# Token embedding, local attention, then full attention beside a top-two expert mixture

A Trainium2 kernel in raw Bass, and a series of changes to it. Each change is traced through the code, then its result is given.

For each of four batch rows the kernel gathers embeddings into `h`, runs windowed attention with an output projection into `h2`, and then adds full attention and a gated mixture of eight experts into `y`. Each engine runs its own instruction stream inside one block, with a prologue, a `Fori` loop over three rows and a last row; work for row `b + 1` is interleaved with row `b`. Queries and keys are split into three bf16 parts, written to `scratch` in DRAM and read back stacked in `QS` and `KS`, so that one matmul sums the part products. Scores for the maxima go through the two `SC` banks, attention scores and expert products through the four `ST` banks, and `OB` and `X` hold outputs, biases and turned tiles. Order across engines is made by hand-placed counting semaphores; most waits inside a row use thresholds `at(b, per_batch, k)`, which grow with the row.

## The inputs

The reference program's inputs, by name, type and shape:

~~~text
x: int32 [4, 512]
L0_tok_W: float32 [50257, 256]
L0_attn_Wq: float32 [256, 256]
L0_attn_bq: float32 [256]
L0_attn_Wk: float32 [256, 256]
L0_attn_bk: float32 [256]
L0_attn_Wv: float32 [256, 256]
L0_attn_bv: float32 [256]
L0_attn_Wo: float32 [256, 256]
L0_attn_bo: float32 [256]
L0_ffn_W_qkv: float32 [256, 768]
L0_ffn_b_qkv: float32 [768]
L0_ffn_W_gate: float32 [256, 8]
L0_ffn_b_gate: float32 [8]
L0_ffn_W_experts: float32 [8, 256, 256]
L0_ffn_b_experts: float32 [8, 256]
~~~

## The kernel

This version passes the check below. Parts that the changes do not touch are left out, as marked.

~~~python
from contextlib import ExitStack
import numpy as np
import concourse.bass as bass
from concourse import mybir
F32 = mybir.dt.float32
BF16 = mybir.dt.bfloat16
I32 = mybir.dt.int32
U32 = mybir.dt.uint32
ALU = mybir.AluOpType
ACT = mybir.ActivationFunctionType
AX = mybir.AxisListType
P = 128
B = 4
T = 512
NT = T // P
D = 256
NC = D // P
H = 16
HD = D // H
G = 4
GH = H // G
E = 8
TOP_K = 2
PARTS = 3
K_OF_Q = (3, 2, 1)
NB = sum(K_OF_Q)
SHIFT_ROW = NB * HD
KROWS = SHIFT_ROW + 2
VW = 32
UNITS = G * NT
LEAD = (7, 6)
EPS = 1e-5
NEG = -1.0e38
SCALE = float(HD) ** -0.5
TWO_ONES = float(np.array([0x3F803F80], np.uint32).view(np.float32)[0])
LOCAL, FULL = 0, 1
SMAX_TILES = (2, 4)
EXPS = (1, 2)
PAIRS = NT * E // 4
BESIDE = [0, 0, 4, 4, 4, 4, 4, 4, 0]
BIAS_PAIR = 2
FIRST_SHIFT = 2
def at(b, per_batch, k):
    return b * per_batch + k
def expert_bank(s):
    return 2 * (s // E) + s % 2, s % E // 2, s % 4
def ahead_of(kind, b, u, more):
    head = u + LEAD[kind]
    if head < H:
        return [(kind, b, SMAX_TILES[kind] * head + i) for i in range(SMAX_TILES[kind])]
    if kind == FULL and more:
        first, end = (-(-SMAX_TILES[LOCAL] * LEAD[LOCAL] * (head - H + j) // LEAD[FULL]) for j in (0, 1))
        return [(LOCAL, b + 1, k) for k in range(first, end)]
    return []
def tower(nc, x, tok_w, wq, bq, wk, bk, wv, bv, wo, bo, wqkv, bqkv, wg, bg, wexp, bexp, out):
    with ExitStack() as ctx:
        def sb(name, shape, dt=F32):
            return ctx.enter_context(nc.sbuf_tensor(name, shape, dt))
        def sem(name):
            return ctx.enter_context(nc.semaphore(name))
        def both(name):
            return [sem(f"local_{name}"), sem(f"full_{name}")]
        ids = sb("ids", [P, B * NT], I32)
        h = sb("h", [P, B * NT, D])
# ... lines 65 to 82 left out
        QS = [sb(f"QS{k}", [P, H, T], BF16) for k in (0, 1)]
        KS = [sb(f"KS{k}", [P, H, T], BF16) for k in (0, 1)]
        VS = [sb(f"VS{k}", [P, NT, H, VW]) for k in (0, 1)]
        prob = sb("prob", [P, 2, GH, T])
        OT = sb("OT", [P, T])
        AO = xn[FULL]
        AOT = xT[FULL]
        AF = sb("AF", [P, NT, GH * HD])
# ... lines 91 to 117 left out
        SC = [ctx.enter_context(nc.psum_tensor(f"SC{i}", [P, T], F32)) for i in (0, 1)]
        ST = ctx.enter_context(nc.psum_tensor("ST", [P, 4, T], F32))
        OB = ctx.enter_context(nc.psum_tensor("OB", [P, T], F32))
        X = ctx.enter_context(nc.psum_tensor("X", [P, T], F32))
# ... lines 122 to 125 left out
        scratch = [nc.dram_tensor(f"scratch{k}", [4, HD, PARTS, 8, T], BF16).ap() for k in (0, 1)]
# ... lines 127 to 149 left out
        s_written = both("parts_written")
        s_stacked = [both("stacked_low"), both("stacked_high")]
        s_sc_ps = both("row_scores")
        s_max = both("maxima")
        s_sh1 = both("shift_first_part")
        s_sh = both("shift")
# ... lines 156 to 164 left out
        s_norm = both("group_normalised")
        s_hb = sem("bo_added")
        s_ao_ps = sem("AO_turned")
        s_ao = sem("AOT")
        s_wo_ps = sem("projected")
        s_h2 = sem("h2")
        s_gate_ps = sem("gate_in_psum")
        s_gs = sem("gate_steps")
        s_gexp = sem("gate_exp")
        s_comb = sem("comb")
        s_comb_ps = sem("comb_turned")
        s_combT = sem("combT")
        s_eb_ps = sem("expert_bias_in_psum")
        s_yb = sem("biases_added")
        s_moe_ps = sem("expert_in_psum")
        s_moe = sem("expert_added")
        s_yadd = sem("attention_added")
        s_out = sem("output_written")
        GATE_STEPS = 9
        QK_LOADS, OTHER_LOADS = 9, 12
        STACK_LOADS = 16 * 2 * PARTS
        block = ctx.enter_context(nc.Block())
        @block.sync
        def _(sp):
            sp.dma_start(ids[:, :], x).then_inc(s_ids, 16)
            for dst, src in ((w_q, wq), (w_k, wk), (w_v, wv)):
                sp.dma_start(dst[:, :, :], src.rearrange("(c p) n -> p c n", p=P)).then_inc(s_w, 16)
            for j, src in enumerate((bq, bk)):
                for c in range(NC):
                    sp.dma_start(qk_bias[LOCAL][:, j, c:c + 1], src[c * P:(c + 1) * P].unsqueeze(1)).then_inc(s_w, 16)
            for dst, src in ((v_bias[LOCAL], bv), (o_bias, bo)):
                sp.dma_start(dst[:, :], src.rearrange("(a n) -> a n", a=1).to_broadcast([P, D])).then_inc(s_w, 16)
            sp.dma_start(w_o[:, :, :], wo.rearrange("(c p) n -> p c n", p=P)).then_inc(s_w2, 16)
            sp.dma_start(w_qkv[:, :, :], wqkv.rearrange("(c p) n -> p c n", p=P)).then_inc(s_w2, 16)
            sp.dma_start(w_gate[:, :, :], wg.rearrange("(c p) n -> p c n", p=P)).then_inc(s_w2, 16)
            for c in range(NC):
                sp.dma_start(w_exp[:, c, :, :], wexp[:, c * P:(c + 1) * P, :].rearrange("e p n -> p e n"))\
                    .then_inc(s_w2, 16)
            for j in range(2):
                for c in range(NC):
                    sp.dma_start(qk_bias[FULL][:, j, c:c + 1], bqkv[j * D + c * P:j * D + (c + 1) * P].unsqueeze(1))\
                        .then_inc(s_w2, 16)
            sp.dma_start(v_bias[FULL][:, :], bqkv[2 * D:3 * D].rearrange("(a n) -> a n", a=1).to_broadcast([P, D]))\
                .then_inc(s_w2, 16)
            sp.dma_start(gate_bias[:, :], bg.rearrange("(a n) -> a n", a=1).to_broadcast([P, E])).then_inc(s_w2, 16)
            sp.dma_start(exp_bias[:, :], bexp).then_inc(s_w2, 16)
            def stack(kind, b, m):
                for i in (2 * m, 2 * m + 1):
                    for a, s_part in enumerate((s_part1, s_part2, s_part3)):
                        sp.wait_ge(s_part[kind], at(b, 4, i + 1))
                        sp.dma_start(scratch[kind][i, :, a].rearrange("r n t -> n r t"), parts[kind][:, i, a, :])\
                            .then_inc(s_written[kind], 16)
                sp.wait_ge(s_written[kind], at(b, 64 * PARTS, 32 * PARTS * (m + 1)))
                heads, at_row = slice(8 * m, 8 * (m + 1)), 0
                for a, n in enumerate(K_OF_Q):
# ... lines 220 to 222 left out
                    for dst, src in ((QS, q[:, a:a + 1].to_broadcast([HD, n, 8 * T])), (KS, k[:, 0:n])):
                        sp.dma_start(dst[kind][rows, heads, :].rearrange("r n t -> r (n t)"), src)\
                            .then_inc(s_stacked[m][kind], 16)
            def shift_rows(kind, b, g):
                sp.wait_ge(s_shT[kind], at(b, G, g + 1))
                for j in range(2):
                    sp.dma_start(QS[kind][SHIFT_ROW + j:SHIFT_ROW + j + 1, g * GH:(g + 1) * GH, :],
                                 shiftT[kind][j * GH:(j + 1) * GH, :]).then_inc(s_shrow[kind], 16)
            out_v = out.rearrange("b (w p) d -> b p w d", p=P)
            def row(b, more):
                for g in range(1, G):
                    shift_rows(LOCAL, b, g)
                if more:
                    stack(LOCAL, b + 1, 0)
                for m in range(NC):
                    stack(FULL, b, m)
                if more:
                    stack(LOCAL, b + 1, 1)
                for g in range(G):
                    shift_rows(FULL, b, g)
                if more:
                    shift_rows(LOCAL, b + 1, 0)
                sp.wait_ge(s_yadd, at(b, G, G))
                sp.dma_start(out_v[b], y[:, :, :]).then_inc(s_out, 16)
            for m in range(NC):
                stack(LOCAL, 0, m)
            shift_rows(LOCAL, 0, 0)
            with sp.Fori(0, B - 1) as b:
                row(b, True)
            row(B - 1, False)
            for kind in (LOCAL, FULL):
                sp.wait_ge(s_written[kind], at(B, 64 * PARTS, 0))
            sp.wait_ge(s_out, at(B, 16, 1))
        @block.gpsimd
        def _(pool):
            pool.memset(minus_half[:, :], -0.5).then_inc(s_zero, 1)
            pool.memset(eps[:, :], EPS).then_inc(s_zero, 1)
            pool.memset(ident[:, :], 0.0).then_inc(s_zero, 1)
            pool.memset(ident_bf[:, :], 0.0).then_inc(s_zero, 1)
            pool.memset(mask_q[:, :], 0.0).then_inc(s_zero, 1)
            pool.memset(mask_k[:, :], 0.0).then_inc(s_zero, 1)
            pool.memset(before[:, :, :], 1.0).then_inc(s_zero, 1)
            def gather(t):
                pool.indirect_dma_start(
                    h[:, t, :], None, tok_w,
                    bass.IndirectOffsetOnAxis(ap=ids[:, t:t + 1].bitcast(U32), axis=0),
                ).then_inc(s_first if t < NT else s_gather, 16)
            pool.wait_ge(s_ids, 16)
            for t in range(NT):
                gather(t)
            pool.wait_ge(s_zero, 7)
            for m in (ident, ident_bf):
                pool.affine_select(out=m[:, :], in_=m[:, :], compare_op=ALU.not_equal, fill=1.0, base=0,
                                   pattern=[[-1, P]], channel_multiplier=1).then_inc(s_const, 1)
            pool.affine_select(out=mask_q[:, :], in_=mask_q[:, :], compare_op=ALU.is_ge, fill=NEG, base=0,
                               pattern=[[-1, P]], channel_multiplier=1).then_inc(s_const, 1)
            pool.affine_select(out=mask_k[:, :], in_=mask_k[:, :], compare_op=ALU.is_ge, fill=NEG, base=0,
                               pattern=[[1, P]], channel_multiplier=-1).then_inc(s_const, 1)
            pool.affine_select(out=before[:, :, :], in_=before[:, :, :], compare_op=ALU.is_gt, fill=0.0,
                               base=0, pattern=[[1, E], [-1, E]], channel_multiplier=0).then_inc(s_const, 1)
            def inv_std(kind, b):
                pool.wait_ge(s_mv[kind], at(b, 2, 2))
                pool.tensor_tensor(var_eps[:, :], var[kind][:, :], eps[:, :], ALU.add)\
                    .then_inc(s_eps[kind], 1)
                pool.wait_ge(s_eps[kind], at(b, 1, 1))
                pool.tensor_tensor(rstd[kind][:, :], var_eps[:, :], minus_half[:, :], ALU.pow)\
                    .then_inc(s_rstd[kind], 1)
            def third_part(kind, b, i):
                pool.wait_ge(s_part2[kind], at(b, 4, i + 1))
                pool.tensor_tensor(parts[kind][:, i, 2, :], rest[kind][:, i % 2, :], parts[kind][:, i, 1, :],
                                   ALU.subtract).then_inc(s_part3[kind], 1)
            def add_bo(b):
                pool.wait_ge(s_xn[LOCAL], at(b, NT, NT))
                for t in range(NT):
                    pool.tensor_tensor(h[:, b * NT + t, :], h[:, b * NT + t, :], o_bias[:, :], ALU.add)\
                        .then_inc(s_hb, 1)
            def row(b, more):
                if more:
                    inv_std(LOCAL, b + 1)
                    for i in (0, 1):
                        third_part(LOCAL, b + 1, i)
                inv_std(FULL, b)
                if more:
                    for i in (2, 3):
                        third_part(LOCAL, b + 1, i)
                for i in range(4):
                    third_part(FULL, b, i)
                if more:
                    add_bo(b + 1)
                for g in range(G):
                    pool.wait_ge(s_norm[FULL], at(b, G, g + 1))
                    pool.wait_ge(s_moe, at(b, NT * E, NT * E))
                    part = y[:, :, g * GH * HD:(g + 1) * GH * HD]
                    pool.tensor_tensor(part, part, AF[:, :, :], ALU.add).then_inc(s_yadd, 1)
            inv_std(LOCAL, 0)
            for i in range(4):
                third_part(LOCAL, 0, i)
            pool.wait_ge(s_w, 16 * QK_LOADS)
            add_bo(0)
            pool.wait_ge(s_stacked[1][LOCAL], STACK_LOADS)
            for t in range(NT, B * NT):
                gather(t)
            with pool.Fori(0, B - 1) as b:
                row(b, True)
            row(B - 1, False)
        @block.scalar
        def _(act):
            def first_part(kind, b, i):
                act.wait_ge(s_qk_ps[kind], at(b, 4, i + 1))
                act.activation(parts[kind][:, i, 0, :], qk_bank[kind][i], ACT.Identity,
                               bias=qk_bias[kind][:, i % 2, i // 2:i // 2 + 1]).then_inc(s_part1[kind], 1)
            def second_part(kind, b, i):
                act.wait_ge(s_rest[kind], at(b, 4, i + 1))
                act.copy(parts[kind][:, i, 1, :], rest[kind][:, i % 2, :]).then_inc(s_part2[kind], 1)
            def copy_AO(b, c):
                act.wait_ge(s_ao_ps, at(b, NC, c + 1))
                act.copy(AOT[:, c, :], ST[:, c, :]).then_inc(s_ao, 1)
# ... lines 340 to 344 left out
            def copy_OT(kind, b, g):
                act.wait_ge(s_pv[kind], at(b, UNITS, NT * (g + 1)))
                if g > 0:
                    act.wait_ge(s_OT_ps[kind], at(b, G, g))
                elif kind == FULL:
                    act.wait_ge(s_OT_ps[LOCAL], at(b, G, G))
                act.copy(OT[:, :], OB[:, :]).then_inc(s_OT[kind], 1)
# ... lines 352 to 366 left out
            def slots(kind, b, more):
                for u in range(UNITS):
                    exps(kind, b, u)
                    if u % 4 == 1 + kind and u < 12:
                        copy_shift(kind, b, u // 4 + 1)
                    if u == 14 and kind == FULL and more:
                        copy_shift(LOCAL, b + 1, 0)
                    if u % 4 == 0 and u > 0:
                        copy_OT(kind, b, u // 4 - 1)
                copy_OT(kind, b, G - 1)
            def row(b, more):
                slots(LOCAL, b, more)
                copy_AO(b, 0)
                if more:
                    first_part(LOCAL, b + 1, 0)
                    first_part(LOCAL, b + 1, 1)
                copy_AO(b, 1)
                if more:
                    second_part(LOCAL, b + 1, 0)
                    second_part(LOCAL, b + 1, 1)
                    first_part(LOCAL, b + 1, 2)
                    first_part(LOCAL, b + 1, 3)
                for c in range(NC):
                    act.wait_ge(s_xT_ps[FULL], at(b, NC, c + 1))
                    act.copy(xT[FULL][:, c, :], xT_bank[FULL][c]).then_inc(s_xT[FULL], 1)
                if more:
                    second_part(LOCAL, b + 1, 2)
                    second_part(LOCAL, b + 1, 3)
                act.wait_ge(s_gs, at(b, GATE_STEPS, 3))
                act.activation(gexp[:, :, :], logit[:, :, :], ACT.Exp).then_inc(s_gexp, 1)
                for m in range(NC):
                    first_part(FULL, b, 2 * m)
                    first_part(FULL, b, 2 * m + 1)
                    second_part(FULL, b, 2 * m)
                    second_part(FULL, b, 2 * m + 1)
                act.wait_ge(s_comb_ps, at(b, 1, 1))
                act.copy(combT[:, :], X[0:E, :]).then_inc(s_combT, 1)
                copy_shift(FULL, b, 0)
                slots(FULL, b, more)
# ... lines 406 to 417 left out
        def _(dve):
            def row_stats(kind, b, t):
                src = h[:, b * NT + t, :] if kind == LOCAL else h2[:, t, :]
                dve.bn_stats(stats[:, t, :], src).then_inc(s_stats[kind], 1)
            def mean_var(kind, b):
                dve.wait_ge(s_stats[kind], at(b, NT, NT))
                mean_e, sq_e, mean_o, sq_o = (stats[:, :, j] for j in (1, 2, 4, 5))
                dve.tensor_tensor(apart[:, :], mean_e, mean_o, ALU.subtract).then_inc(s_join[kind], 1)
                dve.tensor_tensor(mean[kind][:, :], mean_e, mean_o, ALU.add).then_inc(s_join[kind], 1)
                dve.tensor_tensor(var[kind][:, :], sq_e, sq_o, ALU.add).then_inc(s_join[kind], 1)
                dve.wait_ge(s_join[kind], at(b, 4, 3))
                dve.scalar_tensor_tensor(out=apart[:, :], in0=apart[:, :], scalar=0.25, in1=apart[:, :],
                                         op0=ALU.mult, op1=ALU.mult).then_inc(s_join[kind], 1)
                dve.tensor_scalar(mean[kind][:, :], mean[kind][:, :], 0.5, None, ALU.mult).then_inc(s_mv[kind], 1)
                dve.wait_ge(s_join[kind], at(b, 4, 4))
                dve.scalar_tensor_tensor(out=var[kind][:, :], in0=var[kind][:, :], scalar=1.0 / D, in1=apart[:, :],
                                         op0=ALU.mult, op1=ALU.add).then_inc(s_mv[kind], 1)
            def norm_apply(kind, b):
                dve.wait_ge(s_rstd[kind], at(b, 1, 1))
                for t in range(NT):
                    src = h[:, b * NT + t, :] if kind == LOCAL else h2[:, t, :]
                    dve.tensor_scalar(xn[kind][:, t, :], src, mean[kind][:, t:t + 1], rstd[kind][:, t:t + 1],
                                      ALU.subtract, ALU.mult).then_inc(s_xn[kind], 1)
            def copy_x(b):
                for c in range(NC):
                    dve.wait_ge(s_xT_ps[LOCAL], at(b, NC, c + 1))
                    dve.tensor_copy(xT[LOCAL][:, c, :], xT_bank[LOCAL][c]).then_inc(s_xT[LOCAL], 1)
            def leave_rest(kind, b, i):
# ... lines 446 to 448 left out
                dve.scalar_tensor_tensor(out=rest[kind][:, i % 2, :], in0=qk_bank[kind][i],
                                         scalar=qk_bias[kind][:, i % 2, i // 2:i // 2 + 1],
                                         in1=parts[kind][:, i, 0, :], op0=ALU.add, op1=ALU.subtract)\
                    .then_inc(s_rest[kind], 1)
            def store_v(kind, b, j):
                dve.wait_ge(s_v_ps[kind], at(b, 2, j + 1))
                dve.tensor_tensor(VS[kind][:, 2 * j:2 * j + 2, :, 0:HD],
                                  SC[j][:, :].rearrange("p (t n d) -> p t n d", t=2, n=H),
                                  v_bias[kind][:, :].rearrange("p (o n d) -> p o n d", o=1, n=H)
                                  .to_broadcast([P, 2, H, HD]), ALU.add).then_inc(s_v[kind], 1)
            def maxima(kind, b, k):
                n = SMAX_TILES[kind]
                head, i = k // n, k % n
                dve.wait_ge(s_sc_ps[kind], at(b, n * H, k + 1))
                if kind == FULL:
                    dve.tensor_reduce(neg_max[FULL][:, i, head:head + 1], SC[k % 2][:, :], AX.X, ALU.max,
                                      negate=True).then_inc(s_max[kind], 1)
                else:
                    dve.tensor_reduce(neg_max[LOCAL][:, 2 * i:2 * i + 2, head],
                                      SC[k % 2][:, :].rearrange("p (w k) -> p w k", w=2), AX.X, ALU.max,
                                      negate=True).then_inc(s_max[kind], 1)
                if (k + 1) % (n * GH) == 0:
                    g = head // GH
                    own = neg_max[kind][:, :, g * GH:(g + 1) * GH]
                    dve.wait_ge(s_max[kind], at(b, n * H, k + 1))
                    if g > 0:
                        dve.wait_ge(s_shT_ps[kind], at(b, G, g))
                    dve.tensor_copy(shift[kind][:, :, 0:GH], own).then_inc(s_sh1[kind], 1)
                    dve.wait_ge(s_sh1[kind], at(b, G, g + 1))
                    dve.tensor_tensor(shift[kind][:, :, GH:2 * GH], own, shift[kind][:, :, 0:GH], ALU.subtract)\
                        .then_inc(s_sh[kind], 1)
            def normalise(kind, b, g):
# ... lines 481 to 483 left out
                dve.wait_ge(s_rden[kind], at(b, G, g + 1))
                if kind == FULL and g > 0:
                    dve.wait_ge(s_yadd, at(b, G, g))
                dst = AF[:, :, :] if kind == FULL else AO[:, :, g * GH * HD:(g + 1) * GH * HD]
                for t in range(NT):
                    last = dve.tensor_tensor(dst[:, t, :].rearrange("p (i d) -> p i d", i=GH), o[:, t, :, 0:HD],
                                             rden[:, t, :].unsqueeze(2).to_broadcast([P, GH, HD]), ALU.mult)
                last.then_inc(s_norm[kind], 1)
            def slots(kind, b, more):
                for u in range(UNITS):
                    if u % 4 == 2 - 2 * kind and u >= 6:
                        normalise(kind, b, u // 4 - 1 - kind)
                    for step in ahead_of(kind, b, u, more):
                        maxima(*step)
                    if kind == LOCAL and more and u == 9:
                        dve.wait_ge(s_gather, 16 * NT * (B - 1))
                        for t in range(NT):
                            row_stats(LOCAL, b + 1, t)
                        mean_var(LOCAL, b + 1)
                    if kind == LOCAL and more and u == 11:
                        norm_apply(LOCAL, b + 1)
                    if kind == LOCAL and more and u == 13:
                        copy_x(b + 1)
                for g in range(G - 1 - kind, G):
                    normalise(kind, b, g)
            def gate_step(b, ins, k):
                ins.then_inc(s_gs, 1)
                dve.wait_ge(s_gs, at(b, GATE_STEPS, k))
            def gate_logits(b):
                def step(ins, k):
                    gate_step(b, ins, k)
# ... lines 515 to 521 left out
                def step(ins, k):
                    gate_step(b, ins, k)
# ... lines 524 to 535 left out
                                              in1=gexp[:, :, :], op0=ALU.is_lt, op1=ALU.mult), 9)
                dve.tensor_tensor(comb[:, :, :], rank[:, :, :],
                                  grec[:, :].unsqueeze(2).to_broadcast([P, NT, E]), ALU.mult).then_inc(s_comb, 1)
            def add_biases(b, n):
                dve.wait_ge(s_moe, at(b, NT * E, n))
                for j in range(2):
                    dve.wait_ge(s_eb_ps, at(b, 2, j + 1))
                    src = (OB, X)[j][:, :].rearrange("p (t n) -> p t n", t=2)
                    dve.tensor_tensor(y[:, 2 * j:2 * j + 2, :], src, y[:, 2 * j:2 * j + 2, :], ALU.add)\
                        .then_inc(s_yb, 1)
            def add_expert(b, n):
                last_pair = n >= 4 * (PAIRS - 1)
                turn, half = (n % 4 // 2, n % 2) if last_pair else (n % 2, n % 4 // 2)
                s = 2 * (n // 4) + turn
                t, j, bank = expert_bank(s)
                e = 2 * j + half
                if half == 0:
                    dve.wait_ge(s_moe_ps, at(b, NT * E // 2, s + 1))
                if n == 0:
                    dve.wait_ge(s_comb, at(b, 1, 1))
                elif n == 4 * BIAS_PAIR:
                    dve.wait_ge(s_yb, at(b, 2, 2))
                elif n % (2 * E) >= 2:
                    dve.wait_ge(s_moe, at(b, NT * E, n if last_pair and half == 1 else n - 1))
                dve.scalar_tensor_tensor(out=y[:, t, :], in0=ST[:, bank, (e % 2) * D:(e % 2 + 1) * D],
                                         scalar=comb[:, t, e:e + 1], in1=y[:, t, :],
                                         op0=ALU.mult, op1=ALU.add).then_inc(s_moe, 1)
            def row(b, more):
                slots(LOCAL, b, more)
                if more:
                    leave_rest(LOCAL, b + 1, 0)
                    leave_rest(LOCAL, b + 1, 1)
                dve.wait_ge(s_hb, at(b, NT, NT))
                dve.wait_ge(s_out, at(b, 16, 1))
                for j in range(2):
                    dve.wait_ge(s_wo_ps, at(b, 2, j + 1))
                    dve.tensor_tensor(h2[:, 2 * j:2 * j + 2, :],
                                      ST[:, j, :].rearrange("p (t n) -> p t n", t=2),
                                      h[:, bass.ds(b * NT + 2 * j, 2), :], ALU.add).then_inc(s_h2, 1)
                    dve.wait_ge(s_h2, at(b, 2, j + 1))
                    row_stats(FULL, b, 2 * j)
                    row_stats(FULL, b, 2 * j + 1)
                mean_var(FULL, b)
                if more:
                    store_v(LOCAL, b + 1, 0)
                norm_apply(FULL, b)
                if more:
                    leave_rest(LOCAL, b + 1, 2)
                    leave_rest(LOCAL, b + 1, 3)
                    store_v(LOCAL, b + 1, 1)
                gate_logits(b)
                for i in range(4):
                    leave_rest(FULL, b, i)
                gate_weights(b)
                for j in range(2):
                    store_v(FULL, b, j)
                k = 0
                for q in range(PAIRS + 1):
                    if q == BIAS_PAIR + 1:
                        add_biases(b, 4 * (q - 1))
                    adds = range(4 * (q - 1), 4 * q) if q > 0 else range(0)
                    for i in range(max(len(adds), BESIDE[q])):
                        if i < len(adds):
                            add_expert(b, adds[i])
                        if i < BESIDE[q]:
                            maxima(FULL, b, k)
                            k += 1
                slots(FULL, b, more)
            def set_ones(k):
                dve.memset(KS[k][SHIFT_ROW:KROWS, :, :].bitcast(F32), TWO_ONES).then_inc(s_ones, 1)
                dve.memset(VS[k][:, :, :, HD + 1:VW], 0.0).then_inc(s_ones, 1)
                dve.memset(VS[k][:, :, :, HD:HD + 1], 1.0).then_inc(s_ones, 1)
            dve.memset(apart[:, :], 0.0).then_inc(s_out, 1)
            set_ones(LOCAL)
            dve.wait_ge(s_first, 16 * NT)
            for t in range(NT):
                row_stats(LOCAL, 0, t)
            mean_var(LOCAL, 0)
            norm_apply(LOCAL, 0)
            copy_x(0)
            dve.wait_ge(s_w, 16 * QK_LOADS)
            for i in range(4):
                leave_rest(LOCAL, 0, i)
            for j in range(2):
                store_v(LOCAL, 0, j)
            set_ones(FULL)
            for k in range(LEAD[LOCAL] * SMAX_TILES[LOCAL]):
                maxima(LOCAL, 0, k)
            dve.wait_ge(s_w2, 16 * OTHER_LOADS)
            with dve.Fori(0, B - 1) as b:
                row(b, True)
            row(B - 1, False)
        @block.tensor
        def _(pe):
            def turn_x(kind, b):
                for t in range(NT):
                    pe.wait_ge(s_xn[kind], at(b, NT, t + 1))
                    for c in range(NC):
# ... lines 634 to 637 left out
            def project_qk(kind, b, i):
                pe.wait_ge(s_xT[kind], at(b, NC, NC))
                j, m = i % 2, i // 2
                for c in range(NC):
                    w = (w_q, w_k)[j][:, c, m * P:(m + 1) * P] if kind == LOCAL else \
                        w_qkv[:, c, j * D + m * P:j * D + (m + 1) * P]
                    mm = pe.matmul(qk_bank[kind][i], w, xT[kind][:, c, :], start=(c == 0), stop=(c == NC - 1))
                mm.then_inc(s_qk_ps[kind], 1)
            def project_v(kind, b, j):
                if kind == LOCAL:
                    pe.wait_ge(s_rest[LOCAL], at(b, 4, j + 1))
                for t in (2 * j, 2 * j + 1):
                    for c in range(NC):
                        w = w_v[:, c, :] if kind == LOCAL else w_qkv[:, c, 2 * D:3 * D]
                        mm = pe.matmul(SC[j][:, (t % 2) * D:(t % 2 + 1) * D], xT[kind][:, c, t * P:(t + 1) * P], w,
                                       start=(c == 0), stop=(c == NC - 1))
                mm.then_inc(s_v_ps[kind], 1)
            def row_scores(kind, b, k):
                n = SMAX_TILES[kind]
                head, i = k // n, k % n
                if k >= 2:
                    pe.wait_ge(s_max[kind], at(b, n * H, k - 1))
                elif kind == FULL:
                    pe.wait_ge(s_v[FULL], at(b, 2, 2))
                elif isinstance(b, int) and b == 0:
                    pe.wait_ge(s_v[LOCAL], 2)
                else:
                    pe.wait_ge(s_max[FULL], at(b - 1, 4 * H, 4 * H))
                if head % 8 == 0 and i == 0:
                    pe.wait_ge(s_stacked[head // 8][kind], at(b, STACK_LOADS, STACK_LOADS))
                bank = SC[k % 2]
                if kind == FULL:
                    pe.matmul(bank[:, :], QS[FULL][0:SHIFT_ROW, head, i * P:(i + 1) * P], KS[FULL][0:SHIFT_ROW, head, :],
                              start=True, stop=True).then_inc(s_sc_ps[FULL], 1)
                    return
                for w in (2 * i, 2 * i + 1):
                    q = QS[LOCAL][0:SHIFT_ROW, head, w * P:(w + 1) * P]
                    o = (w % 2) * 2 * P
                    if w > 0:
                        pe.matmul(bank[:, o:o + 2 * P], q, KS[LOCAL][0:SHIFT_ROW, head, (w - 1) * P:(w + 1) * P],
                                  start=(w % 2 == 0), stop=False, skip_group_check=True)
                    else:
                        for j in range(2):
                            pe.matmul(bank[:, j * P:(j + 1) * P], q, KS[LOCAL][0:SHIFT_ROW, head, 0:P],
                                      start=(j == 0), stop=False, skip_group_check=True)
                        pe.matmul(bank[:, 0:P], ident_bf[:, :], mask_q[:, :], start=False, stop=False,
                                  skip_group_check=True)
                    mm = pe.matmul(bank[:, o + P:o + 2 * P], ident_bf[:, :], mask_q[:, :], start=False,
                                   stop=(w % 2 == 1), skip_group_check=True)
                mm.then_inc(s_sc_ps[LOCAL], 1)
            def turn_shift(kind, b, g):
                pe.wait_ge(s_sh[kind], at(b, G, g + 1))
                for t in range(NT):
                    mm = pe.transpose(X_bf[0:2 * GH, t * P:(t + 1) * P], shift[kind][:, t, :], ident_bf[:, :])
                mm.then_inc(s_shT_ps[kind], 1)
            def scores(kind, b, u, e):
                g, kt = u // NT, u % NT
                if kt == 0 and e == 0:
                    pe.wait_ge(s_shrow[kind], at(b, 32 * G, 32 * (g + 1)))
                keys = slice(kt * P, (kt + 1) * P)
                if kind == FULL:
                    if u > 0:
                        pe.wait_ge(s_prob[FULL], at(b, 2 * UNITS, 2 * (u - 1) + e + 1))
                    else:
                        pe.wait_ge(s_moe, at(b, NT * E, NT * E - 4 + 4 * e))
                    for i in (2 * e, 2 * e + 1):
                        head = g * GH + i
                        mm = pe.matmul(ST[:, i, :], KS[FULL][0:KROWS, head, keys], QS[FULL][0:KROWS, head, :],
                                       start=True, stop=True)
                    mm.then_inc(s_st_ps[FULL], 1)
                    return
                if u >= 2:
                    pe.wait_ge(s_prob[LOCAL], at(b, UNITS, u - 1))
                w = 2 * P if kt < NT - 1 else P
                for i in range(GH):
                    head = g * GH + i
                    bank = ST_local[:, 4 * (u % 2) + i, :]
                    pe.matmul(bank[:, 0:w], KS[LOCAL][0:KROWS, head, keys], QS[LOCAL][0:KROWS, head, kt * P:kt * P + w],
                              start=(i % 2 == 0), stop=False, skip_group_check=True)
                    mm = pe.matmul(bank[:, 0:P], ident_bf[:, :], mask_k[:, :], start=False, stop=(i % 2 == 1),
                                   skip_group_check=True)
                mm.then_inc(s_st_ps[LOCAL], 1)
            def times_v(kind, b, u, half=0):
                g, kt = u // NT, u % NT
                pe.wait_ge(s_prob[kind], at(b, EXPS[kind] * UNITS, EXPS[kind] * (u + 1)))
                if u == 0:
                    pe.wait_ge(s_v[kind], at(b, 2, 2))
                if kt == 0:
                    if g > 0:
                        pe.wait_ge(s_OT[kind], at(b, G, g))
                    elif kind == FULL:
                        pe.wait_ge(s_yb, at(b, 2, 1))
                w = 2 * P if kt < NT - 1 else P
                columns = slice(half * 2 * P, (half + 1) * 2 * P) if kind == FULL else slice(kt * P, kt * P + w)
                source = columns if kind == FULL else slice(0, w)
                for i in range(GH):
                    mm = pe.matmul(OB[VW * i:VW * (i + 1), columns], VS[kind][:, kt, g * GH + i, :],
                                   prob[:, u % 2, i, source], start=(kt == 0 and half == 0),
                                   stop=(kt == NT - 1), skip_group_check=True)
                if kind == LOCAL or half == 1:
                    mm.then_inc(s_pv[kind], 1)
            def turn_O(kind, b, g):
# ... lines 740 to 743 left out
            def slots(kind, b, more):
                for u in range(UNITS):
                    ahead = ahead_of(kind, b, u, more)
                    quarters = [ahead[i * len(ahead) // 4:(i + 1) * len(ahead) // 4] for i in range(4)]
                    if kind == FULL:
                        scores(kind, b, u, 0)
                        for step in quarters[0]:
                            row_scores(*step)
                        scores(kind, b, u, 1)
                        for step in quarters[1]:
                            row_scores(*step)
                    else:
                        if u > 0:
                            scores(kind, b, u, 0)
                        for step in quarters[0] + quarters[1]:
                            row_scores(*step)
                    if u % 4 == 1 + kind and u < 12:
                        pe.wait_ge(s_shT[kind], at(b, G, u // 4 + 1))
                        if u // 4 == 2:
                            pe.wait_ge(s_norm[kind], at(b, G, 1))
                        turn_shift(kind, b, u // 4 + 1)
                    if u == 14 and kind == FULL and more:
                        pe.wait_ge(s_norm[FULL], at(b, G, 2))
                        turn_shift(LOCAL, b + 1, 0)
                    if u == 15 and kind == FULL:
                        turn_O_in(kind, b, u, more)
                    if u > 0:
                        times_v(kind, b, u - 1)
                    for step in quarters[2]:
                        row_scores(*step)
                    if u > 0 and kind == FULL:
                        times_v(kind, b, u - 1, 1)
                    for step in quarters[3]:
                        row_scores(*step)
                    if u % 4 == 1 + 2 * kind and u >= 5 and u < 15:
                        turn_O_in(kind, b, u, more)
                    if kind == LOCAL and more and u == 12:
                        turn_x(LOCAL, b + 1)
                    if kind == LOCAL and more and u == 14:
                        project_qk(LOCAL, b + 1, 0)
                for half in range(1 + kind):
                    times_v(kind, b, UNITS - 1, half)
            def turn_O_in(kind, b, u, more):
                if u < 12:
                    pe.wait_ge(s_shT[kind], at(b, G, u // 4 + 2))
                elif kind == FULL and more:
                    pe.wait_ge(s_shT[LOCAL], at(b + 1, G, 1))
                else:
                    pe.wait_ge(s_norm[kind], at(b, G, 2))
                turn_O(kind, b, u // 4 - 1)
            def last_group(kind, b):
                pe.wait_ge(s_norm[kind], at(b, G, G - 1))
                turn_O(kind, b, G - 1)
            def turn_AO(b, c):
                pe.wait_ge(s_norm[LOCAL], at(b, G, 2 * (c + 1)))
                for t in range(NT):
                    mm = pe.transpose(ST[:, c, t * P:(t + 1) * P], AO[:, t, c * P:(c + 1) * P], ident[:, :])
                mm.then_inc(s_ao_ps, 1)
            def two_experts(b, s, c):
                t, j, bank = expert_bank(s)
                if c == 0 and s == 0:
                    pe.wait_ge(s_rest[FULL], at(b, 4, 4))
                elif c == 0 and s >= 4:
                    pe.wait_ge(s_moe, at(b, NT * E, 4 * (s // 2 - 2) + 3 + s % 2))
                mm = pe.matmul(ST[:, bank, :], xT[FULL][:, c, t * P:(t + 1) * P], w_exp[:, c, 2 * j:2 * j + 2, :],
                               start=(c == 0), stop=(c == NC - 1))
                if c == NC - 1:
                    mm.then_inc(s_moe_ps, 1)
            def row(b, more):
                slots(LOCAL, b, more)
                turn_AO(b, 0)
                last_group(LOCAL, b)
# ... lines 816 to 839 left out
                if more:
                    pe.wait_ge(s_rest[LOCAL], at(b + 1, 4, 4))
                for i in range(4):
                    project_qk(FULL, b, i)
# ... lines 844 to 847 left out
                k = 0
                for q in range(PAIRS + 1):
                    for i in range(4):
                        if q < PAIRS:
                            two_experts(b, 2 * q + i // 2, i % 2)
                        for _ in range(BESIDE[q] * i // 4, BESIDE[q] * (i + 1) // 4):
                            row_scores(FULL, b, k)
                            k += 1
                            if k == GH * SMAX_TILES[FULL] + FIRST_SHIFT:
                                pe.wait_ge(s_yb, at(b, 2, 2))
                                turn_shift(FULL, b, 0)
                    if q == BIAS_PAIR - 1:
                        pe.wait_ge(s_comb, at(b, 1, 1))
                        for t in range(NT):
                            mm = pe.transpose(X[0:E, t * P:(t + 1) * P], comb[:, t, :], ident[:, :])
                        mm.then_inc(s_comb_ps, 1)
                    if q == BIAS_PAIR:
                        pe.wait_ge(s_combT, at(b, 1, 1))
                        for j in range(2):
# ... lines 867 to 881 left out
            for k in range(LEAD[LOCAL] * SMAX_TILES[LOCAL]):
                row_scores(LOCAL, 0, k)
                if k + 1 == GH * SMAX_TILES[LOCAL] + FIRST_SHIFT:
                    turn_shift(LOCAL, 0, 0)
            pe.wait_ge(s_rest[LOCAL], 4)
            pe.wait_ge(s_ones, 6)
            pe.wait_ge(s_w2, 16 * OTHER_LOADS)
# ... lines 889 to 892 left out
_INS = ['x', 'L0_tok_W', 'L0_attn_Wq', 'L0_attn_bq', 'L0_attn_Wk', 'L0_attn_bk', 'L0_attn_Wv', 'L0_attn_bv',
        'L0_attn_Wo', 'L0_attn_bo', 'L0_ffn_W_qkv', 'L0_ffn_b_qkv', 'L0_ffn_W_gate', 'L0_ffn_b_gate',
        'L0_ffn_W_experts', 'L0_ffn_b_experts']
def kernel(**inputs):
# ... lines 897 to 900 left out
    for name in _INS:
# ... lines 902 to 906 left out
        args.append(nc.dram_tensor(f"in_{name}", a.shape, mybir.dt.from_np(a.dtype), kind="ExternalInput").ap())
    out = nc.dram_tensor("out", (B, T, D), F32, kind="ExternalOutput").ap()
# ... lines 909 to 912 left out
~~~

## The check

Each version is built for the chip and then run in the instruction-level simulator with its race detector on. The run must end, and the outputs must be finite and agree with the reference within bounds. A version can fail by a data race (a PSUM bank conflict among them), a semaphore race, a deadlock, NaN or inf, wrong values, a read of memory that it has not written, or a refusal by the build. The simulator fills memory that was never written with NaN and refuses most reads of bytes that still belong to an earlier tile.

## Change 1, to the kernel above

~~~diff
--- before.py
+++ after.py
@@ -37,7 +37,7 @@
 SMAX_TILES = (2, 4)
 EXPS = (1, 2)
 PAIRS = NT * E // 4
-BESIDE = [0, 0, 4, 4, 4, 4, 4, 4, 0]
+BESIDE = [0, 4, 4, 4, 4, 4, 4, 0, 0]
 BIAS_PAIR = 2
 FIRST_SHIFT = 2
 def at(b, per_batch, k):
@@ -664,7 +664,7 @@
                 else:
                     pe.wait_ge(s_max[FULL], at(b - 1, 4 * H, 4 * H))
                 if head % 8 == 0 and i == 0:
-                    pe.wait_ge(s_stacked[head // 8][kind], at(b, STACK_LOADS, STACK_LOADS))
+                    pe.wait_ge(s_stacked[head // 8][kind], at(b, 16 * 2 * NB, 16 * 2 * NB))
                 bank = SC[k % 2]
                 if kind == FULL:
                     pe.matmul(bank[:, :], QS[FULL][0:SHIFT_ROW, head, i * P:(i + 1) * P], KS[FULL][0:SHIFT_ROW, head, :],
@@ -699,7 +699,7 @@
                     if u > 0:
                         pe.wait_ge(s_prob[FULL], at(b, 2 * UNITS, 2 * (u - 1) + e + 1))
                     else:
-                        pe.wait_ge(s_moe, at(b, NT * E, NT * E - 4 + 4 * e))
+                        pe.wait_ge(s_moe, at(b, NT * E, NT * E))
                     for i in (2 * e, 2 * e + 1):
                         head = g * GH + i
                         mm = pe.matmul(ST[:, i, :], KS[FULL][0:KROWS, head, keys], QS[FULL][0:KROWS, head, :],
~~~

The change moves the early full-attention row scores one expert pair forward, writes the `s_stacked` threshold with `NB` in place of `PARTS`, and has both first `scores` calls wait for all expert additions. Two things are to be checked: whether `row_scores` and `maxima` meet no circular wait under the new `BESIDE`, and whether the loads that `stack` issues raise `s_stacked` by `16 * 2 * NB` per batch.

The new `BESIDE` adds up to 24. In pass `q`, `two_experts` waits for additions of pair `q - 2`, made in vector pass `q - 1`; score `k` waits for maxima `k - 2`. No circle lies there. The `s_moe` wait for 32 is reachable, because all 32 `add_expert` calls stand before `slots(FULL, b, more)`.

`stack` loops over the three entries of `K_OF_Q` with two loads in each, so one call raises `s_stacked[m][kind]` by 3 x 2 x 16 = 96. `NB` is `sum(K_OF_Q)` = 6, so the threshold for batch 0 becomes 16 x 2 x 6 = 192.

The tensor engine meets it in the prologue, at `row_scores(LOCAL, 0, 0)`, with 96 present. The next 96 belong to `stack(LOCAL, b + 1, 0)`, queued on sync behind `shift_rows(LOCAL, 0, 0)`, which waits for `s_shT[LOCAL]` at 1. That shift needs `turn_shift(LOCAL, 0, 0)`, queued behind ten `row_scores`, and eight `maxima`, the first waiting for `s_sc_ps[LOCAL]` at 1 from the parked scores. The circle is closed.

Verdict: it deadlocks.

Result: the version deadlocked.

~~~text
DeadlockException: Deadlock detected!
simulate(): machine quiescent with 54 timeline(s) still parked — deadlock:
  core 0 I-113: parked on SemWait { wait: SyncWait { sync_type: semaphore, id: 154, ant_name: Some("local_shiftT"), wait_mode: sem_ge_imm, wait_value: Some(1), wait_reg: None }, receive_overhead_ns: 0 }
  core 0 I-1178: parked on SemWait { wait: SyncWait { sync_type: semaphore, id: 144, ant_name: Some("local_row_scores"), wait_mode: sem_ge_imm, wait_value: Some(1), wait_reg: None }, receive_overhead_ns: 7 }
  core 0 I-1180: parked on DeviceAcquire { device: Engine { engine: DVE, component: WAIT_STAGE }, role: OTHER, parts: DeviceParts { mask: 65535, mode: 0 } }
  core 0 I-1182: parked on DeviceAcquire { device: Engine { engine: DVE, component: WAIT_STAGE }, role: OTHER, parts: DeviceParts { mask: 65535, mode: 0 } }
[cut]
~~~

## Change 2, to the kernel above

~~~diff
--- before.py
+++ after.py
@@ -37,7 +37,7 @@
 SMAX_TILES = (2, 4)
 EXPS = (1, 2)
 PAIRS = NT * E // 4
-BESIDE = [0, 0, 4, 4, 4, 4, 4, 4, 0]
+BESIDE = [0, 2, 4, 4, 4, 4, 4, 2, 0]
 BIAS_PAIR = 2
 FIRST_SHIFT = 2
 def at(b, per_batch, k):
@@ -251,7 +251,7 @@
                 row(b, True)
             row(B - 1, False)
             for kind in (LOCAL, FULL):
-                sp.wait_ge(s_written[kind], at(B, 64 * PARTS, 0))
+                sp.wait_ge(s_written[kind], at(B, 64, 0))
             sp.wait_ge(s_out, at(B, 16, 1))
         @block.gpsimd
         def _(pool):
@@ -317,11 +317,10 @@
             inv_std(LOCAL, 0)
             for i in range(4):
                 third_part(LOCAL, 0, i)
+            for t in range(NT, B * NT):
+                gather(t)
             pool.wait_ge(s_w, 16 * QK_LOADS)
             add_bo(0)
-            pool.wait_ge(s_stacked[1][LOCAL], STACK_LOADS)
-            for t in range(NT, B * NT):
-                gather(t)
             with pool.Fori(0, B - 1) as b:
                 row(b, True)
             row(B - 1, False)
~~~

The change spreads `BESIDE` over seven pairs, lowers the final `s_written` wait to `64` per batch, and issues the later gathers before `add_bo(0)` without the `s_stacked` wait. Two things are to be checked: whether the earlier gathers write only `h` tiles that no unordered instruction touches, and whether every `scratch` write is known complete at the end without the larger `s_written` count.

`gather(t)` for `t` from 4 to 15 writes `h[:, t, :]` and adds 16 to `s_gather`. For batch 0, `row_stats`, `norm_apply`, `add_bo(0)` and the `h2` sum touch only tiles 0 to 3. Later tiles are first read by `row_stats(LOCAL, b + 1, t)`, behind `dve.wait_ge(s_gather, 16 * NT * (B - 1))`: 192, all twelve gathers. `add_bo(b + 1)` waits for `s_xn[LOCAL]` behind that. The dropped `s_stacked` wait guarded no byte of `h`.

Each `stack` call writes `scratch` with six DMAs, 96 counts, then waits for 192b + 96(m + 1), the whole sum so far. For `b = 3`, `m = 1` that is 768 for each kind, on the sync queue ahead of the final wait. The final 256 is already exceeded, and every write has landed.

`BESIDE` still adds up to 24. `two_experts` in pass `q` needs additions of pair `q - 2`, made in vector pass `q - 1`, and score `k` needs maxima `k - 2`. Score 0 stands before the `comb` transposes of pass 1, but the scalar engine makes all its full-attention parts ahead of its `s_comb_ps` wait. The eighteenth score falls in pass 5; `turn_shift` then needs `s_yb` from vector pass 3 and maxima 15, at the second place of vector pass 5, where the additions in front use products of tensor pass 4. The spread closes no circle.

Verdict: it passes the check.

Result: the version passed the check.

## Change 3, to the kernel above

~~~diff
--- before.py
+++ after.py
@@ -37,7 +37,7 @@
 SMAX_TILES = (2, 4)
 EXPS = (1, 2)
 PAIRS = NT * E // 4
-BESIDE = [0, 0, 4, 4, 4, 4, 4, 4, 0]
+BESIDE = [0, 4, 4, 4, 4, 4, 4, 0, 0]
 BIAS_PAIR = 2
 FIRST_SHIFT = 2
 def at(b, per_batch, k):
@@ -595,11 +595,16 @@
                         add_biases(b, 4 * (q - 1))
                     adds = range(4 * (q - 1), 4 * q) if q > 0 else range(0)
                     for i in range(max(len(adds), BESIDE[q])):
-                        if i < len(adds):
+                        if q == PAIRS and i < len(adds):
                             add_expert(b, adds[i])
-                        if i < BESIDE[q]:
+                        if i < BESIDE[q] and q < PAIRS:
                             maxima(FULL, b, k)
                             k += 1
+                        if q < PAIRS and i < len(adds):
+                            add_expert(b, adds[i])
+                for i in range(BESIDE[PAIRS]):
+                    maxima(FULL, b, k)
+                    k += 1
                 slots(FULL, b, more)
             def set_ones(k):
                 dve.memset(KS[k][SHIFT_ROW:KROWS, :, :].bitcast(F32), TWO_ONES).then_inc(s_ones, 1)
@@ -621,6 +626,7 @@
             set_ones(FULL)
             for k in range(LEAD[LOCAL] * SMAX_TILES[LOCAL]):
                 maxima(LOCAL, 0, k)
+            dve.wait_ge(s_gather, 16 * NT * (B - 1))
             dve.wait_ge(s_w2, 16 * OTHER_LOADS)
             with dve.Fori(0, B - 1) as b:
                 row(b, True)
~~~

The change moves the early row scores one pair forward, puts each `maxima` ahead of its `add_expert` except in the last pass, and adds a `s_gather` wait before the batch loop. Two things are to be checked: whether the scores each `maxima` needs never wait on an `add_expert` queued behind it, and whether `s_gather` can reach its count without vector work queued after that wait.

In vector pass `q`, below the last, the `maxima` at place `i` now stands before `add_expert` of pair `q - 1`. Its score comes from tensor pass `q`, behind `two_experts` calls that wait for `s_moe` at 4(q - 2) + 3 and 4(q - 2) + 4. Those additions belong to pair `q - 2` and stand in vector pass `q - 1`. Score `k` also waits for maxima `k - 2`, which is in front. After eighteen scores, in pass 5, `turn_shift` needs `s_yb` at 2 from vector pass 3 and `s_sh[FULL]` from maxima 15 in pass 4. No score depends on an addition behind its `maxima`. Six passes give all 24, and `BESIDE[PAIRS]` is 0.

`s_gather` gets 12 x 16 = 192. Beside `s_ids` and counts of its own, Pool waits before those gathers for `s_mv`, `s_part2`, `s_w`, `s_xn[LOCAL]` and `s_stacked[1][LOCAL]`. Their vector sources, `mean_var`, `norm_apply`, `copy_x` and `leave_rest` of batch 0, stand above the new wait. On sync, both `stack(LOCAL, 0, m)` calls precede `shift_rows(LOCAL, 0, 0)`. The count needs nothing behind the wait.

Verdict: it passes the check.

Result: the version passed the check.
